# A change to a kernel

A Trainium2 kernel in raw Bass. Each change is traced through the code before it is run; then its result is given, and at the end why.

## The inputs

From the reference program:

~~~python
kernel_name = 'mk_hybrid_d2_jaxref_r8_86de9d'
~~~

The reference program's inputs, by name, type and shape:

~~~text
L0_attn_a_input_tensor: float32 [1, 2048, 128]
L0_attn_a_in_proj_w: float32 [512, 128]
L0_attn_a_conv_w: float32 [256, 4]
L0_attn_a_conv_b: float32 [256]
L0_attn_a_x_proj_w: float32 [40, 256]
L0_attn_a_dt_proj_w: float32 [256, 8]
L0_attn_a_dt_proj_b: float32 [256]
L0_attn_a_A_log: float32 [256, 16]
L0_attn_a_D: float32 [256]
L0_attn_a_out_proj_w: float32 [128, 256]
L0_attn_a_norm_w: float32 [128]
L0_attn_a_ffn_w1: float32 [512, 128]
L0_attn_a_ffn_b1: float32 [512]
L0_attn_a_ffn_w2: float32 [128, 512]
L0_attn_a_ffn_b2: float32 [128]
L0_attn_a_ffn_norm_w: float32 [128]
L0_attn_b_g_ln: float32 [128]
L0_attn_b_Wq: float32 [128, 128]
L0_attn_b_Wkv: float32 [128, 256]
L0_attn_b_Wo: float32 [128, 128]
L0_ffn_Wg: float32 [8, 128]
L0_ffn_W1: float32 [8, 256, 128]
L0_ffn_b1: float32 [8, 256]
L0_ffn_W2: float32 [8, 256, 128]
L0_ffn_b2: float32 [8, 256]
L0_ffn_W3: float32 [8, 128, 256]
L0_ffn_b3: float32 [8, 128]
L1_attn_a_W_in: float32 [128, 512]
L1_attn_a_conv_w: float32 [256, 4]
L1_attn_a_conv_b: float32 [256]
L1_attn_a_W_x: float32 [256, 40]
L1_attn_a_W_dt: float32 [8, 256]
L1_attn_a_b_dt: float32 [256]
L1_attn_a_A_log: float32 [256, 16]
L1_attn_a_D: float32 [256]
L1_attn_a_W_out: float32 [256, 128]
L1_attn_b_w_in: float32 [384, 128]
L1_attn_b_w_out: float32 [128, 128]
L1_ffn_qweights: int32 [6, 128, 128]
L1_ffn_scales: float32 [6, 128, 8]
L1_ffn_biases: float32 [6, 128]
L1_ffn_lora_a: float32 [6, 32, 128]
L1_ffn_lora_b: float32 [6, 128, 32]
L1_ffn_ln_gamma: float32 [3, 128]
L1_ffn_ln_beta: float32 [3, 128]
~~~

## The kernel

This version passes the check below. Parts that the changes do not touch are left out, as marked.

~~~python
from contextlib import ExitStack, contextmanager
import concourse.bass as bass
import numpy as np
from concourse import mybir
F32 = mybir.dt.float32
BF16 = mybir.dt.bfloat16
I32 = mybir.dt.int32
ALU = mybir.AluOpType
ACT = mybir.ActivationFunctionType
AX = mybir.AxisListType
ds = bass.ds
P = 128
TOK = 2048
NT = TOK // P
CH = 512
NC = TOK // CH
TPC = CH // P
D_IN = 256
NH2 = D_IN // P
NS = 16
RANK = 8
XDBL = RANK + 2 * NS
CONV = 4
# ... lines 24 to 29 stand in the diff
EF = 256
NEF = EF // P
HEADS = 16
DH = P // HEADS
PAIRS = SPL * SPL * DH
ALIBI = 12
NEG = -1e30
QL = 6
LORA = 32
SB = P // HEADS
class Memory:
    count = 0
    def __init__(self, nc, ctx, tag):
        self.nc, self.ctx, self.tag = nc, ctx, tag
    def name(self, n):
        Memory.count += 1
        return f"{self.tag}_{n}_{Memory.count}"
    def sb(self, n, shape, dt=F32):
        return self.ctx.enter_context(self.nc.sbuf_tensor(self.name(n), list(shape), dt))
    def ps(self, n, shape, dt=F32):
        return self.ctx.enter_context(self.nc.psum_tensor(self.name(n), list(shape), dt))
    def sem(self, n):
        return self.nc.alloc_semaphore(self.name(n))
@contextmanager
def fresh_semaphores(nc):
    before = nc.snapshot_sems()
    yield
    nc.clear_and_free_semaphores(nc.allocated_since(before))
    nc.all_engine_barrier()
def tile(i):
    return slice(i * P, (i + 1) * P)
def chunk(c):
    return slice(c * CH, (c + 1) * CH)
# ... lines 63 to 75 left out
    for dst, src, sem in loads:
        eng.dma_start(dst[tuple(slice(None) for _ in dst.shape)], src).then_inc(sem, 16)
class LayerNorm:
    def __init__(self, m, g, x, xn, xT=None, turned=None, rounds=1, w=None, first=0, last=NC):
        self.g, self.x, self.xn, self.xT, self.turned, self.rounds, self.w = g, x, xn, xT, turned, rounds, w
        self.first, self.last = first, last
# ... lines 82 to 89 left out
    def at(self, c, r):
# ... lines 91 to 93 left out
    def spread(self, dve, c, r=0):
# ... lines 95 to 97 left out
        if r:
            dve.wait_ge(self.normed, TPC * (self.at(c, r - 1) + 1))
        for j in range(TPC):
            dve.bn_stats(self.bn[:, TPC * c + j, :], src[:, TPC * c + j, :]).then_inc(self.stats_done, 1)
    def moments(self, dve, c, r=0):
        if not self.here(c):
            return
        done = TPC * self.at(c, r)
# ... lines 106 to 114 left out
    def power(self, pool, c, r=0):
        if not self.here(c):
            return
        pool.wait_ge(self.var_ready, self.at(c, r) + 1)
# ... lines 119 to 121 left out
    def normalise(self, dve, c, r=0):
# ... lines 123 to 125 left out
        dve.wait_ge(self.rstd_ready, self.at(c, r) + 1)
        for i in range(TPC * c, TPC * (c + 1)):
            dve.tensor_scalar(self.xn[:, i, :], src[:, i, :], self.mean_var[:, i, 0:1], self.rstd[:, i:i + 1],
                              ALU.subtract, ALU.mult).then_inc(self.normed, 1)
    def turn(self, pe, c):
        if c >= 2:
            pe.wait_ge(self.copied, c - 1)
        for j in range(TPC):
            if self.here(c):
                pe.wait_ge(self.normed, TPC * self.at(c, self.rounds - 1) + j + 1)
            last = pe.transpose(self.turned[:, c % 2, tile(j)], self.xn[:, TPC * c + j, :], self.g["ident"][:, :])
        last.then_inc(self.turned_ready, 1)
    def copy(self, act, c):
        if self.w is not None and c == 0:
            act.wait_ge(self.w.loaded, self.w.full)
        act.wait_ge(self.turned_ready, c + 1)
        act.activation(self.xT[:, chunk(c)], self.turned[:, c % 2, :], ACT.Identity,
                       scale=1.0 if self.w is None else self.w["gain"][:, 0:1]).then_inc(self.copied, 1)
def keep_warm(pe, bank, g, columns, n):
    for _ in range(n):
        pe.matmul(bank, g["ident"][:, :], columns, start=True, stop=True)
def mamba(nc, g, w, tag, x, xn, finish, normed, loads=()):
    with ExitStack() as ctx:
        m = Memory(nc, ctx, tag)
        gate = m.sb("gate", [P, NH2, TOK])
        u = m.sb("u", [P, NH2, TOK])
        with ExitStack() as inner:
            mi = Memory(nc, inner, tag)
            delta = mi.sb("delta", [P, NH2, TOK])
            du = mi.sb("du", [P, NH2, TOK])
            bc3 = mi.sb("bc3", [SPL * 2 * NS, TOK], BF16)
# ... lines 157 to 164 stand in the diff
    with ExitStack() as ctx:
        m = Memory(nc, ctx, tag)
        with ExitStack() as early:
            me = Memory(nc, early, tag + "in")
            xT = me.sb("xT", [P, TOK])
            raw = me.sb("raw", [P, NH2, CONV - 1 + TOK])
            xd = me.sb("xd", [P, TOK])
            rest = me.sb("rest", [XDBL, 2, CH])
            parts = me.sb("parts", [XDBL, SPL, 2, CH], BF16)
        c_rows = [m.sb(f"c_rows{s}", [P, SCT]) for s in range(2)]
        b_rows = [m.sb(f"b_rows{s}", [P, CH]) for s in range(2)]
        part = [m.sb(f"part{s}", [P, CH]) for s in range(2)]
        decay = [m.sb(f"decay{s}", [P, SCT]) for s in range(2)]
        read = [m.sb(f"read{s}", [P, SCT]) for s in range(2)]
# ... lines 179 to 185 stand in the diff
            me = Memory(nc, early, tag + "in")
            acc = me.ps("acc", [P, RING, CH])
            turned = me.ps("turned", [P, 2, CH])
        drive = m.ps("drive", [P, NH2, SCT])
        psy = m.ps("psy", [P, NH2, SCT])
        norm = LayerNorm(m, g, x, xn, xT, turned, first=normed)
        made = m.sem("made")
        raw_copied = m.sem("raw_copied")
        padded = m.sem("padded")
        own_tap = m.sem("own_tap")
        conv = m.sem("conv")
        u_ready = m.sem("u_ready")
        xd_ready = m.sem("xd_ready")
        gate_ready = m.sem("gate_ready")
        delta_ready = m.sem("delta_ready")
        du_ready = m.sem("du_ready")
        a_exp = m.sem("a_exp")
        chain = m.sem("chain")
        split_0 = m.sem("split_0")
        split_1 = m.sem("split_1")
        split_2 = m.sem("split_2")
        rest_ready = m.sem("rest_ready")
        stacked = [m.sem(f"stacked{s}") for s in range(2)]
        c_stored = [m.sem(f"c_stored{k}") for k in range(NSC)]
        b_turned = m.sem("b_turned")
        b_copied = m.sem("b_copied")
        du_turned = m.sem("du_turned")
        du_copied = m.sem("du_copied")
        rows_spread = m.sem("rows_spread")
        c_loaded = [m.sem(f"c_loaded{s}") for s in range(2)]
        b_loaded = [m.sem(f"b_loaded{s}") for s in range(2)]
        decay_ready = m.sem("decay_ready")
        drive_ready = m.sem("drive_ready")
# ... lines 219 to 224 stand in the diff
        read_ready = m.sem("read_ready")
        summed = m.sem("summed")
        gated = m.sem("gated")
# ... lines 228 to 234 stand in the diff
        for s in range(NC + 1):
            items += [("u", s, h) for h in range(NH2) if s < NC]
            items += [("xd", s - 2, 0)] if s >= 2 else []
            items += [("gate", s - 1, h) for h in range(NH2) if s >= 1]
        TAIL = len(items)
        items += [("dt", 0, 0), ("dt", 0, 1), ("xd", NC - 1, 0)]
        items += [("dt", c, h) for c in range(1, NC) for h in range(NH2)]
        bank_of = [k % RING for k in range(TAIL)] + [0, 1, 6, 2, 3, 4, 5, 6, 7]
        reader = {"u": raw_copied, "xd": xd_ready, "dt": delta_ready, "gate": gate_ready}
        def at_bank(b):
            return acc[:, b, :] if b < RING else turned[:, b - RING, :]
        def bank(what, c, h=0):
            return at_bank(bank_of[items.index((what, c, h))])
        def reads(what, c, h):
            return c + 1 if what == "xd" else NH2 * c + h + 1
        def tap(c, k, h):
            return NH2 * ((CONV - 1) * c + k) + h + 1
        def product_made(what, c, h=0):
# ... lines 253 to 258 stand in the diff
            return (NH2 * q + h) % 3
        @block.tensor
        def _(pe):
# ... lines 262 to 277 stand in the diff
                if what == "u" and h == 0:
                    norm.turn(pe, c)
                before = [j for j in range(k) if bank_of[j] == bank_of[k]]
                if before:
                    what0, c0, h0 = items[before[-1]]
                    pe.wait_ge(reader[what0], reads(what0, c0, h0))
                elif k >= TAIL:
                    pe.wait_ge(norm.copied, NC)
                if what == "u" or what == "gate":
                    if h == 0:
                        pe.wait_ge(norm.copied, c + 1)
                    wt = w["in_T"][:, tile((what == "gate") * NH2 + h)]
                    pe.matmul(bank(what, c, h), wt, xT[:, chunk(c)], start=True, stop=True).then_inc(made, 1)
                elif what == "xd":
                    pe.wait_ge(u_ready, NH2 * (c + 1))
                    for half_ in range(NH2):
                        last = pe.matmul(bank("xd", c), w["x_T"][:, half_, :], u[:, half_, chunk(c)],
                                         start=half_ == 0, stop=half_ == NH2 - 1)
                    last.then_inc(made, 1)
                else:
                    pe.wait_ge(xd_ready, c + 1)
                    if (c, h) == (NC - 1, 1):
                        pe.wait_ge(b_copied, 1)
                    pe.matmul(bank("dt", c, h), w["dt_T"][:, tile(h)], xd[:, chunk(c)],
                              start=True, stop=True).then_inc(made, 1)
            def rows(q):
                if q % NS == 0:
                    for s in range(2):
                        pe.wait_ge(stacked[s], 16 * SPL * (q // NS + 1))
# ... lines 307 to 323 stand in the diff
                    for b in range(NB):
                        pe.matmul(psy[:, h, chunk(b)], diag_d[:, h, :], u[:, h, time(NS * k, b * CH, (b + 1) * CH)],
                                  start=True, stop=False, skip_group_check=True)
            def sum_states(q):
                for h in range(NH2):
                    pe.wait_ge(read_ready, NH2 * q + h + 1)
                    for b in range(NB):
                        last = pe.matmul(psy[:, h, chunk(b)], g["ident"][:, :], read[h][:, chunk(b)],
                                         start=False, stop=q % NS == NS - 1, skip_group_check=True)
                    last.then_inc(summed, 1)
# ... lines 334 to 350 stand in the diff
            pe.wait_ge(du_copied, 2)
# ... lines 352 to 357 stand in the diff
                    pe.wait_ge(gated, NH2 * (q // NS))
                    skip(q // NS)
                sum_states(q)
        @block.scalar
        def _(act):
            def softplus(c):
                for h in range(NH2):
                    act.wait_ge(made, product_made("dt", c, h))
                    act.activation(delta[:, h, chunk(c)], bank("dt", c, h), ACT.Softplus,
                                   bias=w["dt_b"][:, h:h + 1]).then_inc(delta_ready, 1)
            act.wait_ge(w.loaded, w.full)
            act.activation(neg_a[:, :, :], w["a_log"][:, :, :], ACT.Exp).then_inc(a_exp, 1)
            for s in range(NC + 2):
                if 2 <= s < NC + 2:
                    c = s - 2
                    for h in range(NH2):
                        act.wait_ge(conv, tap(c, CONV - 2, h))
                        act.activation(u[:, h, chunk(c)], u[:, h, chunk(c)], ACT.Silu).then_inc(u_ready, 1)
                if s < NC:
                    norm.copy(act, s)
                    for h in range(NH2):
                        act.wait_ge(made, product_made("u", s, h))
                        act.activation(raw[:, h, CONV - 1 + s * CH:CONV - 1 + (s + 1) * CH], bank("u", s, h),
                                       ACT.Copy).then_inc(raw_copied, 1)
                if 2 <= s < NC + 1:
                    c = s - 2
                    act.wait_ge(made, product_made("xd", c))
                    act.activation(xd[:, chunk(c)], bank("xd", c), ACT.Copy).then_inc(xd_ready, 1)
                if 1 <= s <= NC:
                    c = s - 1
                    for h in range(NH2):
                        act.wait_ge(made, product_made("gate", c, h))
                        act.activation(gate[:, h, chunk(c)], bank("gate", c, h), ACT.Silu).then_inc(gate_ready, 1)
            for c in range(NC):
                softplus(c)
# ... lines 393 to 399 stand in the diff
            def exps(q, h):
                if NH2 * q + h == 2:
                    for s in range(2):
                        act.wait_ge(stacked[s], STACKED)
                if NH2 * q + h >= 3:
                    act.wait_ge(scanned, NH2 * q + h - 2)
                act.activation(decay[half(q, h)][:, :], delta[:, h, time(q)], ACT.Exp,
                               scale=neg_a[:, h, q % NS:q % NS + 1]).then_inc(decay_ready, 1)
            def carry_over(q, h):
                if q >= 0 and q // NS + 1 < NSC:
                    act.wait_ge(scanned, NH2 * q + h + 1)
                    act.activation(carry[:, h, q % NS:q % NS + 1], state[half(q, h)][:, SCT - 1:SCT], ACT.Copy).then_inc(carried, 1)
            act.wait_ge(delta_ready, NH2 * NC)
            for q in range(STEPS):
                exps(q, 0)
                if q == 0:
                    act.wait_ge(b_copied, 1)
                    diagonals(0)
# ... lines 418 to 426 stand in the diff
        @block.vector
        def _(dve):
            links = [0]
            def link(ins):
                links[0] += 1
                ins.then_inc(chain, 1)
                dve.wait_ge(chain, links[0])
            dve.memset(raw[:, :, 0:CONV - 1], 0.0).then_inc(padded, 1)
            dve.memset(carry[:, :, :], 0.0).then_inc(cleared, 1)
            norm.stats(dve, 0)
            for s in range(NC + 1):
                if s + 1 < NC:
                    norm.stats(dve, s + 1)
                if s < NC:
                    norm.normalise(dve, s)
                if s == 0:
                    dve.wait_ge(padded, 1)
                    dve.wait_ge(w.loaded, w.full)
                    dve.wait_ge(a_exp, 1)
                    link(dve.tensor_scalar(neg_a[:, :, :], neg_a[:, :, :], -1.0, None, ALU.mult))
                    for h in range(NH2):
                        link(dve.tensor_scalar(diag_d[:, h, :], g["ident"][:, :], w["d"][:, h:h + 1], None, ALU.mult))
                if 1 <= s <= NC:
                    c = s - 1
                    for h in range(NH2):
                        dve.wait_ge(raw_copied, NH2 * c + h + 1)
                        dve.tensor_scalar(u[:, h, chunk(c)], raw[:, h, CONV - 1 + c * CH:CONV - 1 + (c + 1) * CH],
                                          w["conv_w"][:, h, CONV - 1:CONV], w["conv_b"][:, h:h + 1],
                                          ALU.mult, ALU.add).then_inc(own_tap, 1)
                    dve.wait_ge(own_tap, NH2 * (c + 1))
                    for k in range(CONV - 1):
                        for h in range(NH2):
                            if k:
                                dve.wait_ge(conv, tap(c, k - 1, h))
                            dve.scalar_tensor_tensor(u[:, h, chunk(c)], raw[:, h, k + c * CH:k + (c + 1) * CH],
                                                     w["conv_w"][:, h, k:k + 1], u[:, h, chunk(c)],
                                                     ALU.mult, ALU.add).then_inc(conv, 1)
            def times_u(c):
                dve.wait_ge(delta_ready, NH2 * (c + 1))
# ... lines 466 to 477 stand in the diff
                        dve.wait_ge(split_2, NC)
                        dve.wait_ge(c_stored[1], 16 * NB)
                    if NH2 * q + h == 2:
                        for s in range(2):
                            dve.wait_ge(stacked[s], STACKED)
                    if NH2 * q + h >= 3:
                        dve.wait_ge(carried, min(NH2 * q + h - 2, NH2 * NS * (NSC - 1)))
                    dve.wait_ge(decay_ready, NH2 * q + h + 1)
                    if h == 0:
                        dve.wait_ge(drive_ready, q + 1)
                    else:
                        dve.wait_ge(product_ready, q + 1)
                        dve.wait_ge(part_placed, q + 1)
                    if NH2 * q + h >= 3:
                        dve.wait_ge(read_ready, NH2 * q + h - 2)
                    dve.tensor_tensor_scan(state[half(q, h)][:, :], decay[half(q, h)][:, :], drive[:, h, :],
                                           carry[:, h, q % NS:q % NS + 1], ALU.mult, ALU.add).then_inc(scanned, 1)
            def times_gate(k):
                for h in range(NH2):
                    dve.wait_ge(summed, NS * NH2 * (k + 1) - (NH2 - 1 - h))
# ... lines 498 to 515 stand in the diff
                if q % NS == 0:
                    times_gate(q // NS - 1)
            times_gate(NSC - 1)
        @block.gpsimd
        def _(pool):
            def split_rows(c):
                pool.wait_ge(xd_ready, c + 1)
                if c >= 2:
                    pool.wait_ge(stacked[c % 2], 16 * SPL * (c // 2))
                pool.tensor_copy(parts[:, 0, c % 2, :], xd[0:XDBL, chunk(c)]).then_inc(split_0, 1)
                pool.wait_ge(split_0, c + 1)
                pool.tensor_tensor(rest[:, c % 2, :], xd[0:XDBL, chunk(c)], parts[:, 0, c % 2, :], ALU.subtract).then_inc(rest_ready, 1)
                pool.wait_ge(rest_ready, c + 1)
                pool.tensor_copy(parts[:, 1, c % 2, :], rest[:, c % 2, :]).then_inc(split_1, 1)
                pool.wait_ge(split_1, c + 1)
                pool.tensor_tensor(parts[:, 2, c % 2, :], rest[:, c % 2, :], parts[:, 1, c % 2, :],
                                   ALU.subtract).then_inc(split_2, 1)
            def make_part(q):
                pool.wait_ge(b_loaded[q % 2], 16 * (q // 2 + 1))
                if q % NS == 0:
# ... lines 536 to 542 stand in the diff
                if s + 1 < NC:
                    norm.power(pool, s + 1)
                if 2 <= s:
                    split_rows(s - 2)
            make_part(0)
            for k in range(NSC):
                pool.wait_ge(c_stored[k], 16 * NB)
            pool.wait_ge(b_copied, 1)
            for q in range(STEPS):
                if q + 1 < STEPS:
                    make_part(q + 1)
                for h in range(NH2):
                    pool.wait_ge(scanned, NH2 * q + h + 1)
                    if h == 0:
                        pool.wait_ge(c_loaded[q % 2], 16 * (q // 2 + 1))
                    if q:
                        pool.wait_ge(summed, NH2 * (q - 1) + h + 1)
                    pool.tensor_tensor(read[h][:, :], state[half(q, h)][:, :], c_rows[q % 2][:, :], ALU.mult).then_inc(read_ready, 1)
        @block.sync
        def _(sp):
            def row(n, q, first):
                return bc_dram[n:n + 1, time(q, first)].broadcast_to([P, SCT - first])
            def load_rows(q):
                if q % NS == 0:
# ... lines 567 to 573 stand in the diff
            start_loads(sp, loads)
            for c in range(NC):
                if c == NC - 1:
                    sp.wait_ge(made, product_made("gate", NC - 1, 1))
                    sp.wait_ge(conv, tap(NC - 1, CONV - 2, 1))
                    load_rows(0)
                    load_rows(1)
                sp.wait_ge(xd_ready, c + 1)
                sp.dma_start(bc_dram[:, chunk(c)], xd[RANK:XDBL, chunk(c)]).then_inc(c_stored[c // NB], 16)
                sp.wait_ge(split_2, c + 1)
                for s in range(SPL):
                    sp.dma_start(bc3[2 * NS * s:2 * NS * (s + 1), chunk(c)],
                                 parts[RANK:XDBL, s, c % 2, :]).then_inc(stacked[c % 2], 16)
            for q in range(2, STEPS):
                load_rows(q)
def mamba_out_add(nc, g, w, tag, x, xn, gated, raw, eff_all, bias3):
    with ExitStack() as ctx:
        m = Memory(nc, ctx, tag)
        parts = m.sb("parts", [QL // 2, SPL, P], BF16)
        rest = m.sb("rest", [QL // 2, P])
        lora = m.sb("lora", [P, QL, P])
        acc = m.ps("acc", [P, NC, CH])
        psl = m.ps("psl", [P, 2, CH])
        unread = m.ps("unread", [P, CH])
        summed = m.sem("summed")
        added = m.sem("added")
        rest_ready = m.sem("rest_ready")
        scaled = m.sem("scaled")
        lora_copied = m.sem("lora_copied")
# ... lines 603 to 615 left out
        def _(pe):
# ... lines 617 to 621 left out
            for c in range(NC):
                for j in range(TPC):
                    for h in range(NH2):
                        last = pe.matmul(acc[:, c, tile(j)], gated[:, h, tile(TPC * c + j)], w["out_T"][:, h, :],
# ... lines 626 to 629 left out
        def _(dve):
            for c in range(NC):
                dve.wait_ge(summed, c + 1)
                xc = x[:, TPC * c:TPC * (c + 1), :]
                dve.tensor_tensor(xc, acc[:, c, :].rearrange("p (j f) -> p j f", f=P), xc, ALU.add).then_inc(added, 1)
# ... lines 635 to 639 left out
        def _(act):
            act.wait_ge(lora_ready, 1)
            for k in range(2):
                act.activation(lora[:, half * k:half * (k + 1), :], psl[:, k, 0:half * P].rearrange("p (m f) -> p m f", f=P),
                               ACT.Copy).then_inc(lora_copied, 1)
        @block.gpsimd
        def _(pool):
            def scale():
# ... lines 648 to 650 left out
                pool.tensor_scalar(eff_all[:, :, :], eff_all[:, :, :], 1.0 / 7.5, -1.0, ALU.mult, ALU.add).then_inc(scaled, 1)
                pool.wait_ge(scaled, 2)
                pool.tensor_tensor(eff_all[:, :, :], eff_all[:, :, :], raw["scale_T"][:, :, :], ALU.mult).then_inc(scaled, 1)
# ... lines 654 to 672 left out
def mamba_out_ffn(nc, g, w_out, w, tag, x, xn, gated):
    with ExitStack() as ctx:
# ... lines 675 to 702 left out
        def _(pe):
# ... lines 704 to 711 left out
            def turn(c):
                if c:
                    pe.wait_ge(hT_ready, c)
                for j in range(TPC):
                    pe.wait_ge(h_ready, TPC * c + j + 1)
                    last = pe.transpose(pst[:, tile(j)], hm[:, TPC * c + j, :], g["ident"][:, :])
# ... lines 718 to 742 left out
        def _(act):
            def turned(c):
# ... lines 745 to 747 left out
                act.activation(hT[:, :], pst[:, :], ACT.Copy).then_inc(hT_ready, 1)
            act.wait_ge(w.loaded, w.full)
            for c in range(NC):
                if c == 0:
                    turned(0)
# ... lines 753 to 757 left out
                if c + 1 < NC:
                    turned(c + 1)
# ... lines 760 to 767 left out
        def _(dve):
# ... lines 769 to 774 left out
            def rms_of_r():
                link(dve.tensor_tensor(sq[:, :, :], r[:, :, :], r[:, :, :], ALU.mult))
                link(dve.tensor_reduce(ms[:, :], sq[:, :, :], AX.X, ALU.add))
                dve.tensor_scalar(ms[:, :], ms[:, :], 1.0 / P, 1e-12, ALU.mult, ALU.add).then_inc(ms_ready, 1)
                norms[0] += 1
                dve.wait_ge(rms_ready, norms[0])
            def first(c):
# ... lines 782 to 786 left out
                for j in range(TPC):
                    dve.scalar_tensor_tensor(hm[:, TPC * c + j, :], r[:, j, :], rms[:, j:j + 1], w["norm_w"][:, :],
                                             ALU.mult, ALU.mult).then_inc(h_ready, 1)
                dve.wait_ge(h_ready, TPC * (c + 1))
            def second(c):
# ... lines 792 to 796 left out
                for j in range(TPC):
                    link(dve.scalar_tensor_tensor(r[:, j, :], r[:, j, :], rms[:, j:j + 1], w["ffn_norm_w"][:, :],
                                                  ALU.mult, ALU.mult))
# ... lines 800 to 812 left out
def moe(nc, g, w, tag, x, xn, next_rounds):
    with ExitStack() as ctx:
# ... lines 815 to 836 left out
        with ExitStack() as early:
            me = Memory(nc, early, tag + "ln")
            turned = me.ps("turned", [P, 2, CH])
            psl = me.ps("psl", [P, CH])[:, 0:NT * NE].rearrange("p (i e) -> p i e", e=NE)
        norm = LayerNorm(m, g, x, xn, xT, turned, first=NC - 1)
# ... lines 842 to 869 left out
        def _(pe):
            pe.sem_inc(hid_free, SL)
            def tokens(c):
                return chunk(c)
# ... lines 874 to 891 left out
            def turn_weights(c):
                if c >= 2:
                    pe.wait_ge(comb_copied, c - 1)
                for j in range(TPC):
                    last = pe.transpose(psp[:, c % 2, tile(j)], is0[:, TPC * c + j, :], g["ident"][:, :])
                last.then_inc(comb_turned, 1)
            def turn(c):
                pe.wait_ge(o_free, c + 2)
                pe.wait_ge(added, c + 1)
                for j in range(TPC):
                    last = pe.transpose(pst[:, tile(j)], oT[:, tile(j)], g["ident"][:, :])
# ... lines 903 to 941 left out
        def _(act):
# ... lines 943 to 949 left out
            def tail(c, more):
# ... lines 951 to 954 left out
                act.activation(oT[:, :], pso[:, :], ACT.Copy).then_inc(o_free, 1)
# ... lines 956 to 960 left out
            for k in range(K):
# ... lines 962 to 967 left out
                if k in (11, 13):
                    for c in range(k - 11, k - 9):
                        act.wait_ge(comb_turned, c + 1)
                        act.activation(comb_T[:, chunk(c)], psp[:, c % 2, :], ACT.Copy).then_inc(comb_copied, 1)
# ... lines 972 to 975 left out
        def _(dve):
# ... lines 977 to 991 left out
            def find_index(k, marks):
# ... lines 993 to 996 left out
                link(dve.tensor_tensor(marks[:, :, :], marks[:, :, :], last_first, ALU.mult))
# ... lines 998 to 1002 left out
            def softmax():
# ... lines 1004 to 1006 left out
                link(dve.tensor_tensor(weight1[:, :, :], e_gap[:, :, :], weight0[:, :, :], ALU.mult))
            def put_weights():
                link(dve.tensor_tensor(is0[:, :, :], is0[:, :, :], spread(weight0[:, :, :], NE), ALU.mult))
                link(dve.tensor_tensor(is1[:, :, :], is1[:, :, :], spread(weight1[:, :, :], NE), ALU.mult))
                dve.tensor_tensor(is0[:, :, :], is0[:, :, :], is1[:, :, :], ALU.add).then_inc(weights_ready, 1)
            def make_mid(c, k, slot):
# ... lines 1013 to 1015 left out
                dve.scalar_tensor_tensor(mid[:, slot, :], psv[:, f, :], w["b2"][:, e, f:f + 1], silu[:, k % SL, :],
                                         ALU.add, ALU.mult).then_inc(v_free, 1)
            def make_hid(c, k, slot):
# ... lines 1019 to 1023 left out
                dve.tensor_tensor(hid[:, k % SL, :], mid[:, slot, :], w_rows[:, n % WR, :], ALU.mult).then_inc(hid_made, 1)
# ... lines 1025 to 1028 left out
            def tail(c, more):
# ... lines 1030 to 1033 left out
                xc = x_flat[:, chunk(c)]
# ... lines 1035 to 1095 left out
        def _(sp):
            for c in range(NC):
                sp.wait_ge(comb_copied, c + 1)
                sp.dma_start(comb_dram[:, chunk(c)], comb_T[:, chunk(c)]).then_inc(comb_stored[c], 16)
            for c in range(NC):
                sp.wait_ge(comb_stored[c], 16)
                for e in range(NE):
# ... lines 1103 to 1105 left out
                    sp.dma_start(w_rows[:, n % WR, :], comb_dram[e:e + 1, chunk(c)].broadcast_to([P, CH])).then_inc(row_loaded[n % WR], 16)
def qlora_mlp(nc, g, w, tag, x, xn, more):
    with ExitStack() as ctx:
# ... lines 1109 to 1141 left out
        def _(pe):
# ... lines 1143 to 1156 left out
            def turn(n):
                if n >= 2:
                    pe.wait_ge(gelu_done, n - 1)
                for j in range(TPC):
                    pe.wait_ge(normed, TPC * n + j + 1)
                    last = pe.transpose(pst[:, n % 2, tile(j)], yn[:, n % 2, tile(j)], g["ident"][:, :])
# ... lines 1163 to 1179 left out
            for c in range(NC):
# ... lines 1181 to 1183 left out
                for j in range(TPC):
                    last = pe.transpose(psx[:, c % 2, tile(j)], hT[:, tile(TPC * c + j)], g["ident"][:, :])
# ... lines 1186 to 1190 left out
        def _(dve):
            def moments(n):
# ... lines 1193 to 1205 left out
                dve.tensor_scalar(minus_mean[:, n % 2, :], mean_var[:, :, 0], -1.0, None, ALU.mult).then_inc(mean_ready, 1)
                dve.wait_ge(mean_ready, n + 1)
                dve.tensor_scalar(var_eps[:, n % 2, :], mean_var[:, :, 1], 1e-5, None, ALU.add).then_inc(var_ready, 1)
            def residual(n):
# ... lines 1210 to 1213 left out
                dve.scalar_tensor_tensor(hT[:, chunk(c)], psz[:, n % 2, :], w["bias_cols"][:, 2 * b + 1:2 * b + 2],
                                         hT[:, chunk(c)], ALU.add, ALU.add).then_inc(h_ready, 1)
# ... lines 1216 to 1236 left out
        def _(pool):
            norm.power(pool, 0)
            norm.power(pool, 1)
            for n in range(N):
# ... lines 1241 to 1248 left out
                pool.tensor_tensor(shift[:, n % 2, :], minus_mean[:, n % 2, :], rstd[:, n % 2, :],
                                   ALU.mult).then_inc(shift_ready, 1)
# ... lines 1251 to 1275 left out
def attention(nc, g, w, tag, dram, x, xn, alibi):
    with ExitStack() as ctx:
# ... lines 1278 to 1323 left out
        with ExitStack() as early:
            acc = Memory(nc, early, tag + "pr").ps("acc", [P, SPL, CH])
        ps_k = m.ps("ps_k", [P, KB, CH])
        ps_q = m.ps("ps_q", [P, QB, CH])
        with ExitStack() as early:
            turned = Memory(nc, early, tag + "pr").ps("turned", [P, 2, CH])
        ps_o = m.ps("ps_o", [P, 2, CH])
        norm = LayerNorm(m, g, x, xn, xT, turned, rounds=rounds, w=None if alibi else w, first=NC - 1)
# ... lines 1332 to 1374 left out
        q_begins = [min(i for i, (t, kc) in enumerate(q_items) if t // TPC == c) for c in range(NC)]
# ... lines 1376 to 1380 left out
        ends = [max(i for i, item in enumerate(k_items) if item[0] == c) for c in range(NC)]
# ... lines 1382 to 1407 left out
        through = [sum(len(pieces(a)) for a in range(4 * (n // 4 + 1))) for n in range(NK)]
# ... lines 1409 to 1411 left out
        def _(pe):
            def project(c):
                pe.wait_ge(norm.copied, c + 1)
                for o, wt in enumerate((w["wq"], w["wk"])):
                    if c:
                        pe.wait_ge(left[o], c)
                    pe.matmul(acc[:, o, :], wt[:, :], xT[:, chunk(c)], start=True, stop=True).then_inc(projected, 1)
                if c:
                    pe.wait_ge(v_copied, c)
                for j in range(TPC):
                    last = pe.matmul(acc[:, 2, tile(j)], xT[:, tile(TPC * c + j)], w["wv"][:, :], start=True, stop=True)
# ... lines 1423 to 1426 left out
            def part(t, r):
# ... lines 1428 to 1436 left out
            def item(h, n):
# ... lines 1438 to 1447 left out
                for r in range(4):
                    last = pe.matmul(ps_q[32 * r:32 * r + 32, use % QB, 0:width], q_op[h % SLOT][0:NR, part(t, r)],
# ... lines 1450 to 1452 left out
            def scores(b):
# ... lines 1454 to 1460 left out
                for r in range(4):
                    last = pe.matmul(ps_k[32 * r:32 * r + 32, b % KB, 0:width], k_op[h % SLOT][:, part(j, r)],
                                     q_op[h % SLOT][:, c * CH + first:c * CH + first + width], start=True, stop=d < 0,
                                     skip_group_check=True)
                for r in range(4 if d >= 0 else 0):
                    last = pe.matmul(ps_k[32 * r:32 * r + 32, b % KB, 0:P], g["ident_b"][:, part(0, r)],
                                     g["mask_k"][:, :], start=False, stop=True, skip_group_check=True)
                last.then_inc(k_ready, 1)
            def times_v(h, n):
# ... lines 1470 to 1475 left out
                for a, (r, lo, hi) in [(a, piece) for a in range(n, n + 4) for piece in pieces(a)]:
                    j, first = k_items[a][1:3]
                    rows = slice(32 * r, 32 * r + 32)
                    if c == 0 and j:
                        pe.matmul(ps_o[rows, 0, 0:first], zeros[:, :], g["sel"][:, 0:j, :], start=True, stop=True,
                                  skip_group_check=True)
                    pe.matmul(ps_o[rows, c % 2, lo:hi], vh[h % SLOT][:, j, :], probs[:, a % PSLOT, lo - first:hi - first],
# ... lines 1483 to 1545 left out
        def _(act):
            AHEAD = 4
            def second_of_k(c):
                act.wait_ge(left[1], c + 1)
                act.activation(parts[1][:, 1, c, :], rest[1][:, c % 2, :], ACT.Copy).then_inc(second_part[1], 1)
# ... lines 1551 to 1557 left out
            def output(h, c):
# ... lines 1559 to 1563 left out
                act.activation(o_sb[:, c, :], ps_o[:, c % 2, :], ACT.Copy).then_inc(o_read, 1)
            norm.copy(act, 0)
            for c in range(NC):
                for o in range(2):
                    act.wait_ge(projected, 3 * c + o + 1)
                    act.activation(parts[o][:, 0, c, :], acc[:, o, :], ACT.Copy, scale=scale[o]).then_inc(first_part[o], 1)
# ... lines 1570 to 1572 left out
                act.activation(v[:, TPC * c:TPC * (c + 1), :], acc[:, 2, :].rearrange("p (j f) -> p j f", f=P),
                               ACT.Copy).then_inc(v_copied, 1)
# ... lines 1575 to 1584 left out
        def _(dve):
            def use_number(h, c, i):
                return 2 * (NC * (h - FULL) + c) + i
            def remove_first(c):
                for o in range(2):
# ... lines 1590 to 1592 left out
                    dve.scalar_tensor_tensor(rest[o][:, c % 2, :], acc[:, o, :], scale[o], parts[o][:, 0, c, :],
                                             ALU.mult, ALU.subtract).then_inc(left[o], 1)
# ... lines 1595 to 1619 left out
            def add_direct(h, c):
                for i in range(2):
# ... lines 1622 to 1628 left out
                    for j in range(2):
                        xt = x[:, TPC * c + 2 * i + j, :]
                        last = dve.scalar_tensor_tensor(xt, bank[:, j, 0:P], inv_col[:, i, j:j + 1], xt, ALU.mult, ALU.add)
# ... lines 1632 to 1676 left out
        def _(pool):
# ... lines 1678 to 1681 left out
            def split_maxima(h):
                def part(s):
                    return max_parts[:, :, :].rearrange("p r n -> p (r n)")[:, s * NT:(s + 1) * NT]
                pool.wait_ge(neg_ready, h + 1)
                pool.tensor_copy(part(0), neg_max[:, :]).then_inc(chain, 1)
                pool.wait_ge(chain, 3 * h + 1)
                pool.tensor_tensor(part(1), neg_max[:, :], part(0), ALU.subtract).then_inc(chain, 1)
                pool.tensor_tensor(max_rest[:, :], neg_max[:, :], part(0), ALU.subtract).then_inc(chain, 1)
                pool.wait_ge(chain, 3 * h + 3)
                pool.tensor_tensor(part(2), max_rest[:, :], part(1), ALU.subtract).then_inc(max_ready, 1)
            def add_upper(c):
                pool.tensor_tensor(oT[0:ROWS, 2, chunk(c)], oT[0:ROWS, 2, chunk(c)], oT[0:ROWS, 3, chunk(c)], ALU.add).then_inc(upper_ready, 1)
            def add_lower(c):
                pool.tensor_tensor(oT[0:ROWS, 0, chunk(c)], oT[0:ROWS, 0, chunk(c)], oT[0:ROWS, 1, chunk(c)], ALU.add).then_inc(lower_ready, 1)
            def add_both(c):
                pool.wait_ge(upper_ready, c + 1)
                pool.wait_ge(lower_ready, c + 1)
                pool.tensor_tensor(oT[0:ROWS, 0, chunk(c)], oT[0:ROWS, 0, chunk(c)], oT[0:ROWS, 2, chunk(c)], ALU.add).then_inc(total_ready, 1)
            def divide(c):
                pool.wait_ge(total_ready, c + 1)
                pool.wait_ge(share_loaded[c], 16)
                pool.tensor_tensor(oT[0:ROWS, 0, chunk(c)], oT[0:ROWS, 0, chunk(c)], share[:, chunk(c)], ALU.mult).then_inc(divided, 1)
# ... lines 1704 to 1739 left out
        def _(sp):
            def store_parts(c):
                for s, ready in enumerate((first_part, second_part, third_part)):
                    sp.wait_ge(ready[0], c + 1)
                    sp.dma_start(q_dram[:, s, :, chunk(c)], parts[0][:, s, c, :]).then_inc(stored[c], 16)
                for ready in (first_part, second_part, third_part):
                    sp.wait_ge(ready[1], c + 1)
                sp.dma_start(k_dram[:, :, :, chunk(c)].rearrange("h d s t -> (h d) s t"),
# ... lines 1748 to 1765 left out
            def store(h, c):
                sp.wait_ge(o_read, NC * h + c + 1)
                for r in range(4):
                    rows = slice(32 * r, 32 * r + DH + 1)
                    sp.dma_start(o_dram[h, rows, chunk(c)], o_sb[rows, c, :]).then_inc(o_stored[c], 16)
            def load_output(h):
# ... lines 1772 to 1775 left out
                for c in range(NC):
                    sp.dma_start(sums[h * SB:(h + 1) * SB, c, :, :],
                                 rows[DH, :, chunk(c)].rearrange("r (j t) -> j r t", j=SB)).then_inc(o_back, 16)
# ... lines 1779 to 1781 left out
            def load_first(c):
                sp.wait_ge(stored[c], 64)
                load_tokens(0, chunk(c), head0_loaded[c])
# ... lines 1785 to 1808 left out
            for c in range(NC):
                rows = inv_dram[c, :, :, :].rearrange("h j t -> h (j t)").unsqueeze(1)
                sp.dma_start(share[:, chunk(c)], rows.broadcast_to([FULL, DH, CH])).then_inc(share_loaded[c], 16)
# ... lines 1812 to 1818 left out
CONST = ["ident", "minus_half"]
CONST_LATE = ["ident_b", "ones_row", "ones_3", "sel", "iota", "mask_q", "mask_k"]
# ... lines 1821 to 1878 left out
def constants():
    bf = mybir.dt.np(BF16)
    k, q = np.arange(P)[:, None], np.arange(P)[None, :]
    sel = np.zeros((SPL, 2 * NS, NS, P), np.float32)
    for n in range(NS):
        sel[:, n, n] = 1
    slopes = (2.0 ** (-8.0 / HEADS * (np.arange(HEADS, dtype=np.float32) + 1.0))).astype(np.float32)
    pos = np.arange(TOK)
    hi, lo = (pos // P * P).astype(np.float32), (pos % P).astype(np.float32)
    qa, ka = np.zeros((HEADS, ALIBI, TOK), np.float32), np.zeros((HEADS, ALIBI, TOK), np.float32)
    rest = slopes.copy()
    for s in range(SPL):
        part = rest.astype(bf).astype(np.float32)
        rest = rest - part
        for r, p in enumerate((hi, lo)):
            row = 4 * s + 2 * r
            qa[:, row], ka[:, row] = part[:, None], p
            qa[:, row + 1], ka[:, row + 1] = p, -part[:, None]
    return {
# ... lines 1898 to 1901 left out
        "c_sel": sel.reshape(SPL * 2 * NS, NS, P).astype(bf),
# ... lines 1903 to 1910 left out
def layouts(i):
# ... lines 1912 to 1917 left out
    def last_heads(wo):
        a = np.zeros((4, P // 4, 2, P + 2), wo.dtype)
        for i, h in enumerate((HEADS - 2, HEADS - 1)):
# ... lines 1921 to 1974 left out
~~~

## The check

Each version is built for the chip and then run in the instruction-level simulator with its race detector on. The run must end, and the outputs must be finite and agree with the reference within bounds. A version can fail by a data race, a semaphore race, a deadlock, NaN or inf, wrong values, a read of memory that it has not written, or a refusal by the build. The simulator fills memory that was never written with NaN and refuses most reads of bytes that still belong to an earlier tile.

## Change 1, to the kernel above

~~~diff
--- before.py
+++ after.py
@@ -24,6 +24,10 @@
 SPL = 3
 SCT = 1024
 NSC = TOK // SCT
+DIAGONALS = 5
+FIRST = 2
+MADE = DIAGONALS * P
+LATE = SCT - MADE
 FF = 512
 NF = FF // P
 NE = 8
@@ -157,8 +161,8 @@
             bc_dram = nc.dram_tensor(tag + "_bc_rows", (2 * NS, TOK), F32, kind="Internal").ap()
             neg_a = mi.sb("neg_a", [P, NH2, NS])
             diag_d = mi.sb("diag_d", [P, NH2, P])
-            du_T = mi.sb("du_T", [P, NSC, TPC, P])
-            b_cols = mi.sb("b_cols", [P, NSC, TPC, XDBL])
+            du_T = mi.sb("du_T", [P, NSC, DIAGONALS + FIRST, P])
+            b_cols = mi.sb("b_cols", [P, NSC, DIAGONALS, XDBL])
             mamba_state(nc, g, w, tag + "st", x, xn, u, gate, delta, du, du_T, b_cols, bc3, bc_dram, neg_a, diag_d, normed, loads)
         finish(gate)
 def mamba_state(nc, g, w, tag, x, xn, u, gate, delta, du, du_T, b_cols, bc3, bc_dram, neg_a, diag_d, normed, loads):
@@ -179,7 +183,7 @@
         state = [m.sb(f"state{s}", [P, SCT]) for s in range(1, 3)]
         decay.append(m.sb("decay2", [P, SCT]))
         state.insert(0, m.sb("state0", [P, SCT]))
-        diag_b = [m.sb(f"diag_b{s}", [P, TPC, P]) for s in range(2)]
+        diag_b = [m.sb(f"diag_b{s}", [P, DIAGONALS, P]) for s in range(2)]
         carry = m.sb("carry", [P, NH2, NS])
         RING = 6
         with ExitStack() as early:
@@ -219,6 +223,8 @@
         part_ready = m.sem("part_ready")
         diag_ready = m.sem("diag_ready")
         product_ready = m.sem("product_ready")
+        first_made = m.sem("first_made")
+        late_made = m.sem("late_made")
         part_placed = m.sem("part_placed")
         scanned = m.sem("scanned")
         carried = m.sem("carried")
@@ -228,7 +234,6 @@
         cleared = m.sem("cleared")
         NB = SCT // CH
         STEPS = NSC * NS
-        MADE = SCT - CH
         STACKED = 16 * SPL * NC // 2
         block = ctx.enter_context(nc.Block())
         items = []
@@ -253,6 +258,7 @@
             return items.index((what, c, h)) + 1
         def early_chunk(k):
             return k * SCT // CH
+        turned_tiles = [(1, j) for j in range(DIAGONALS)] + [(0, j) for j in range(FIRST)]
         def time(q, first=0, last=SCT):
             return slice(q // NS * SCT + first, q // NS * SCT + last)
         def half(q, h):
@@ -262,16 +268,17 @@
             def turn_b():
                 pe.wait_ge(norm.copied, NC)
                 for k in range(NSC):
-                    pe.wait_ge(xd_ready, early_chunk(k) + 1)
-                    for j in range(TPC):
-                        at = (TPC * k + j) * XDBL
+                    pe.wait_ge(xd_ready, early_chunk(k) + 2)
+                    for j in range(DIAGONALS):
+                        at = (DIAGONALS * k + j) * XDBL
                         last = pe.transpose(turned[:, 1, at:at + XDBL], xd[0:XDBL, tile(TPC * early_chunk(k) + j)], g["ident"][0:XDBL, 0:XDBL])
                 last.then_inc(b_turned, 1)
             def turn_du(k):
-                pe.wait_ge(du_ready, early_chunk(k) + 1)
-                pe.wait_ge(delta_ready, NH2 * (k + 1) + 1)
-                for j in range(TPC):
-                    last = pe.transpose(acc[:, 2 * (k + 1), tile(j)], du[:, 1, tile(TPC * early_chunk(k) + j)], g["ident"][:, :])
+                pe.wait_ge(du_ready, early_chunk(k) + 2)
+                pe.wait_ge(delta_ready, NH2 * (k + 1) + 2)
+                for n, (h, j) in enumerate(turned_tiles):
+                    last = pe.transpose(acc[:, 2 * (k + 1) + n // TPC, tile(n % TPC)],
+                                        du[:, h, tile(TPC * early_chunk(k) + j)], g["ident"][:, :])
                 last.then_inc(du_turned, 1)
             def make(k):
                 what, c, h = items[k]
@@ -307,17 +314,27 @@
                 if q:
                     pe.wait_ge(scanned, NH2 * (q - 1) + 1)
                 for b in range(NB):
-                    last = pe.matmul(drive[:, 0, chunk(b)], g["sel"][:, q % NS, :], bc3[:, time(q, b * CH, (b + 1) * CH)],
+                    lo, hi = max(b * CH, FIRST * P), (b + 1) * CH
+                    last = pe.matmul(drive[:, 0, lo:hi], g["sel"][:, q % NS, :], bc3[:, time(q, lo, hi)],
                                      start=True, stop=True)
                 last.then_inc(rows_spread, 1)
-            def products(q):
+            def first_products(q):
                 pe.wait_ge(diag_ready, q + 1)
                 if q % NS == 0:
                     pe.wait_ge(du_copied, q // NS + 1)
                 if q:
+                    pe.wait_ge(scanned, NH2 * (q - 1) + 1)
+                for j in range(FIRST):
+                    last = pe.matmul(drive[:, 0, tile(j)], du_T[:, q // NS, DIAGONALS + j, :], diag_b[q % 2][:, j, :],
+                                     start=True, stop=True)
+                last.then_inc(first_made, 1)
+            def products(q):
+                if q:
                     pe.wait_ge(scanned, NH2 * q)
-                for j in range(TPC):
+                for j in reversed(range(DIAGONALS)):
                     last = pe.matmul(drive[:, 1, tile(j)], du_T[:, q // NS, j, :], diag_b[q % 2][:, j, :], start=True, stop=True)
+                    if j == TPC:
+                        last.then_inc(late_made, 1)
                 last.then_inc(product_ready, 1)
             def skip(k):
                 for h in range(NH2):
@@ -334,17 +351,19 @@
             pe.wait_ge(w.loaded, w.full)
             for k in range(TAIL + 3):
                 make(k)
-            turn_b()
             for k in range(TAIL + 3, TAIL + 7):
                 make(k)
+            turn_b()
             pe.wait_ge(g.late.loaded, g.late.full)
             pe.wait_ge(delta_ready, NH2)
             rows(0)
             for k in range(TAIL + 7, len(items)):
                 make(k)
             turn_du(0)
+            first_products(0)
             products(0)
             turn_du(1)
+            first_products(1)
             rows(1)
             products(1)
             pe.wait_ge(delta_ready, NH2 * NC)
@@ -352,6 +371,7 @@
             skip(0)
             for q in range(STEPS):
                 if q and q + 1 < STEPS:
+                    first_products(q + 1)
                     rows(q + 1)
                     products(q + 1)
                 if q % NS == 0 and q:
@@ -393,7 +413,7 @@
             def diagonals(q):
                 if q >= 2:
                     act.wait_ge(product_ready, q - 1)
-                for j in range(TPC):
+                for j in range(DIAGONALS):
                     last = act.activation(diag_b[q % 2][:, j, :], g["ident"][:, :], ACT.Identity,
                                           scale=b_cols[:, q // NS, j, RANK + q % NS:RANK + q % NS + 1])
                 last.then_inc(diag_ready, 1)
@@ -418,9 +438,12 @@
                 exps(q, 1)
                 carry_over(q - 1, 0)
                 act.wait_ge(part_ready, q + 1)
+                act.wait_ge(late_made, q + 1)
+                if q == 0:
+                    act.wait_ge(du_copied, 1)
                 if q:
                     act.wait_ge(scanned, NH2 * q)
-                act.activation(drive[:, 1, MADE:SCT], part[q % 2][:, :], ACT.Copy).then_inc(part_placed, 1)
+                act.activation(drive[:, 1, MADE:SCT], part[q % 2][:, 0:LATE], ACT.Copy).then_inc(part_placed, 1)
                 carry_over(q - 1, 1)
                 if q + 1 < STEPS:
                     diagonals(q + 1)
@@ -466,12 +489,14 @@
                 dve.tensor_tensor(du[:, :, chunk(c)], delta[:, :, chunk(c)], u[:, :, chunk(c)], ALU.mult).then_inc(du_ready, 1)
             def copy_turned(k):
                 dve.wait_ge(du_turned, k + 1)
-                dve.tensor_copy(du_T[:, k, :, :], acc[:, 2 * (k + 1), :].rearrange("p (j f) -> p j f", f=P)).then_inc(du_copied, 1)
+                both = acc[:, 2 * (k + 1):2 * (k + 1) + 2, :].rearrange("p b (j f) -> p (b j) f", f=P)
+                dve.tensor_copy(du_T[:, k, :, :], both[:, 0:DIAGONALS + FIRST, :]).then_inc(du_copied, 1)
             def make_drive(q):
                 if q % NS == 0:
                     dve.wait_ge(du_ready, NB * (q // NS + 1))
+                dve.wait_ge(first_made, q + 1)
                 dve.wait_ge(rows_spread, q + 1)
-                dve.tensor_tensor(drive[:, 0, :], du[:, 0, time(q)], drive[:, 0, :], ALU.mult).then_inc(drive_ready, 1)
+                dve.tensor_tensor(drive[:, 0, FIRST * P:SCT], du[:, 0, time(q, FIRST * P)], drive[:, 0, FIRST * P:SCT], ALU.mult).then_inc(drive_ready, 1)
             def scans(q):
                 for h in range(NH2):
                     if NH2 * q + h == 1:
@@ -498,18 +523,18 @@
                     dve.tensor_tensor(gate[:, h, time(NS * k)], psy[:, h, :], gate[:, h, time(NS * k)], ALU.mult).then_inc(gated, 1)
             dve.wait_ge(made, product_made("xd", NC - 1))
             dve.tensor_copy(xd[:, chunk(NC - 1)], bank("xd", NC - 1)).then_inc(xd_ready, 1)
+            times_u(0)
             dve.wait_ge(b_turned, 1)
-            dve.tensor_copy(b_cols[:, :, :, :], turned[:, 1, 0:NSC * TPC * XDBL].rearrange("p (k j n) -> p k j n", k=NSC, j=TPC)).then_inc(b_copied, 1)
-            times_u(0)
+            dve.tensor_copy(b_cols[:, :, :, :], turned[:, 1, 0:NSC * DIAGONALS * XDBL].rearrange("p (k j n) -> p k j n", k=NSC, j=DIAGONALS)).then_inc(b_copied, 1)
             times_u(1)
             copy_turned(0)
             dve.wait_ge(cleared, 1)
             dve.wait_ge(gate_ready, NH2 * NC)
             make_drive(0)
             times_u(2)
+            times_u(3)
             scans(0)
             copy_turned(1)
-            times_u(3)
             for q in range(1, STEPS):
                 make_drive(q)
                 scans(q)
@@ -536,7 +561,7 @@
                     pool.wait_ge(du_ready, NB * (q // NS + 1))
                 if q >= 2:
                     pool.wait_ge(part_placed, q - 1)
-                pool.tensor_tensor(part[q % 2][:, :], du[:, 1, time(q, MADE)], b_rows[q % 2][:, :],
+                pool.tensor_tensor(part[q % 2][:, 0:LATE], du[:, 1, time(q, MADE)], b_rows[q % 2][:, 0:LATE],
                                    ALU.mult).then_inc(part_ready, 1)
             norm.power(pool, 0)
             for s in range(NC + 2):
@@ -567,7 +592,7 @@
                     sp.wait_ge(c_stored[q // NS], 16 * NB)
                 if q >= 2:
                     sp.wait_ge(part_ready, q - 1)
-                sp.dma_start(b_rows[q % 2][:, :], row(q % NS, q, MADE)).then_inc(b_loaded[q % 2], 16)
+                sp.dma_start(b_rows[q % 2][:, 0:LATE], row(q % NS, q, MADE)).then_inc(b_loaded[q % 2], 16)
                 if q >= 2:
                     sp.wait_ge(read_ready, NH2 * (q - 1))
                 sp.dma_start(c_rows[q % 2][:, :], row(NS + q % NS, q, 0)).then_inc(c_loaded[q % 2], 16)
~~~

### Trace

1. Hunks in order.
 - Constants: DIAGONALS=5, FIRST=2, MADE=640, LATE=384.
 - `du_T` becomes [P,2,7,128] and `b_cols` [P,2,5,40].
 - `diag_b` becomes [P,5,128], twice.
 - Semaphores `first_made` and `late_made` are added; local `MADE` goes; `turned_tiles` is added.
 - `turn_b` and `turn_du` change tiles, banks and waits.
 - `rows` skips columns 0:256; `first_products` is new; `products` runs j=4..0.
 - In the PE order, `turn_b` moves after make(TAIL+6) and `first_products` calls are added.
 - ACT: five diagonals, waits on `late_made` and `du_copied`, part width 384.
 - DVE: two-bank `copy_turned`, `make_drive` from column 256, `times_u(0)` and `times_u(3)` earlier.
 - Pool and SP: widths of 384.

2. PSUM map. `acc` (6 banks) and `turned` (2) are released before `drive` (4) and `psy` (4). So `drive[:,0]` is banks 0-1, `drive[:,1]` banks 2-3, `psy` banks 4-7, with `turned` on 6-7. TAIL = 8+3+8 = 19. The tail banks are dt00:0, dt01:1, xd3:6, dt10:2, dt11:3, dt20:4, dt21:5, dt30:6, dt31:7.

3. Does `turn_b` fit and read finished data? The last offset is (5+4)*40+40 = 400 columns, within 512. For k=0 it reads tiles 0..4 (chunks 0,1) and waits `xd_ready` 2; for k=1 it reads tiles 8..12 (chunks 2,3) and waits 4. The fourth increment is DVE's xd3 copy. PE reached xd3 only after bank 0's earlier reader, gate(3,1), gave `gate_ready` 8, and ACT copies xd2 before that, so the count is unambiguous. Bank 7 is free by `pe.wait_ge(norm.copied, NC)`. The later dt31 in bank 7 waits `b_copied`.

4. Does moving `turn_b` or `times_u(0)` make a cycle? DVE copies xd3, then `times_u(0)` needs `delta_ready` 2. That needs dt00 and dt01, which PE makes before `turn_b`, and ACT's softplus(0). Then `b_turned` arrives, DVE gives `b_copied`, and dt31 is released. `times_u(1)` needs `delta_ready` 4, made from dt10 and dt11, earlier still. No cycle.

5. `turn_du(0)` writes seven tiles: four in bank 2, three in bank 3. It waits `delta_ready` 4, the read of dt11 in bank 3, and `du_ready` 2, covering du tiles 0..4. `turn_du(1)` writes banks 4 and 5 and waits `delta_ready` 6 (dt21, bank 5) and `du_ready` 4 (tiles 8..12). The highest acc index is 5, in bounds. `copy_turned` merges (b j) with strides 512 and 128, which is a uniform 128, and takes exactly the seven written tiles. Reuse of banks 4-5 by `skip(0)` follows `pe.wait_ge(du_copied, 2)`.

6. Can `turn_du(1)` wait for ever? DVE runs make_drive(0), times_u(2), times_u(3), then scans(0). make_drive(0) needs `first_made` 1, from `first_products(0)`, which PE issues before `turn_du(1)`. That needs `du_copied` 1 (DVE, earlier) and `diag_ready` 1 (ACT after exps(0,0), which needs all eight deltas and `b_copied`). All are available.

7. `first_products` values: `turned_tiles` entries 5 and 6 are (0,0) and (0,1), and it reads `du_T[:, k, DIAGONALS + j, :]`. Each product is du transposed back, times diag(b) for token tile j, the same b tile for either half. It writes columns 0:256, while `rows` writes 256:512 and 512:1024. Together they cover 1024 with no gap, and `make_drive` multiplies only 256:1024.

8. Bank 0 now holds three start=True writes. The Trainium skill's PSUM page says such a write clears bits over the bank, not data, and every group here is a single matmul with stop=True. No later accumulation depends on a cleared bit. rows(0) preceding first_products(0) therefore keeps its values.

9. Is bank 0 written while DVE uses it? `first_products(q+1)` waits `scanned` 2q+1, the end of scan (q,0). make_drive waits both `first_made` q+1 and `rows_spread` q+1 before touching banks 0-1. The first trip, rows(0), is guarded by `delta_ready` 2 (dt00, dt01 read). Ordered.

10. Bank 3: PE j=4 covers 512:640, ACT covers 640:1024. ACT waits `late_made` q+1, attached to the j=4 matmul itself; afterwards PE is only in bank 2 for j=3..0. The next j=4 waits `scanned` 2(q+1), after scan (q,1), which waits `part_placed` q+1. ACT also waits `scanned` 2q, and `du_copied` 1 at q=0. The collision suspected from splitting one bank between two engines is shut out by `act.wait_ge(late_made, q + 1)`.

11. `diag_b` reuse: diagonals(q) waits `product_ready` q-1, the j=0 matmul of products(q-2). first_products(q-2) comes earlier on PE, and matmuls complete in program order by the TensorE page of the Trainium skill. Covered, though the first products have no semaphore in that wait.

12. Middle trip q=7. PE first_products(8) needs `diag_ready` 9 and `scanned` 15. ACT gives diagonals(8) after part 7: `late_made` 8 (products(7), previous PE trip), `part_ready` 8, `scanned` 14. Pool's make_part(7) precedes its reads of step 6. Scan (7,1) needs `read_ready` 13, i.e. read (6,0), which needs `summed` 11 from sum_states(5). None needs rows(8), so no ring closes.

13. Boundary q=15 to 16: first_products(16) needs `du_copied` 2, given before step 1's drive; `rows` waits `stacked` 96. On PE trip 16, products(17) waits `scanned` 34, then skip(1) waits `gated` 2, produced after scans(16). That advances. At q=31 nothing is made ahead; 32 increments match 32 waits.

14. part and b_rows: SP moves row columns 640:1024 into 384 columns, and Pool multiplies du 640:1024 by those 384; ACT copies 384. No unwritten column is read. `du_ready` 2 or 4 covers chunk 1 or 3.

15. Aliases in SBUF: read buffers and state1 overlie `xd`. The extra `turn_b` reads there end before `b_turned`; Pool waits `b_copied`, and DVE waited `b_turned`. `diag_b` lies beyond the early region (43032 bytes of it against 49152 before diag_b), even grown.

16. Space: growth is 3072+320+1024 = 4416 bytes per partition. Weights and constants are not printed, so the total cannot be formed. Two more semaphores are also uncounted.

17. Nothing found breaks order, value or progress. The riskiest new access is ACT's write beside PE's j=4 product in bank 3, closed by `act.wait_ge(late_made, q + 1)`. The forecast is a pass, with the unseen SBUF total as the remaining doubt.

Verdict before the run: it passes the check (chance of passing: 85 in 100).

### Result

The version passed the check. It also gave the right result on a Trainium2 chip.

## Why change 1 passed

A near version failed with a data race:

~~~text
PsumBankConflict: PSUM bank conflict (core 0): PE WRITE(m0st_drive_111) and the earlier DVE WRITE(m0st_drive_111) both use PSUM bank 0, partitions 0-31, and nothing orders them: the earlier instruction is DVE instruction #95 and engine PE is only synchronized with DVE instructions through #94.
Prior Instruction I-1545 : DVE TensorTensor wait:S[m0st_rows_spread_144]>=1 out=[dt.float32@m0st_drive_111_set+256:[[2048, 128], [1, 768]]] in=[dt.float32@m0_du_81_set+256:[[4096, 128], [1, 768]], dt.float32@m0st_drive_111_set+256:[[2048, 128], [1, 768]]] op=AluOpType.mult  update:S[m0st_drive_ready_150]++1
[cut]
~~~

From that version to this one (the hunks that bear on the fault; 6 others are left out):

~~~diff
--- before.py
+++ after.py
@@ -489,4 +495,5 @@
                 if q % NS == 0:
                     dve.wait_ge(du_ready, NB * (q // NS + 1))
+                dve.wait_ge(first_made, q + 1)
                 dve.wait_ge(rows_spread, q + 1)
                 dve.tensor_tensor(drive[:, 0, FIRST * P:SCT], du[:, 0, time(q, FIRST * P)], drive[:, 0, FIRST * P:SCT], ALU.mult).then_inc(drive_ready, 1)
@@ -504,5 +511,4 @@
                     if h == 0:
                         dve.wait_ge(drive_ready, q + 1)
-                        dve.wait_ge(first_made, q + 1)
                     else:
                         dve.wait_ge(product_ready, q + 1)
~~~

Change 1 splits `drive[:, 0]` between two producers. `first_products` puts columns 0:256 there by matmul, while `rows` fills 256:1024 for DVE to multiply by `du`. Columns 256:512 share PSUM bank 0 with 0:256, so disjoint columns do not keep the engines apart.

The near version's message shows this. DVE #95, a TensorTensor whose printed wait is `rows_spread` 1, works on `drive` from column 256, 768 elements: `make_drive(0)`. PE is synchronized only through #94, likely `copy_turned(0)`, whose `du_copied` `first_products(0)` awaits. The conflicting PE write is not printed but is likely `first_products(0)`, issued after `rows(0)`. In that version `dve.wait_ge(first_made, q + 1)` stood only before the scan in `scans`, so the multiply and the matmuls could meet in bank 0.

Here the wait stands in `make_drive`, before the multiply, so both matmul groups are complete when DVE enters bank 0. The scan follows through `drive_ready`. PE's return to the bank waits for `scanned` of the previous step.

The deciding rule is the message's: one bank and partitions used by two engines with nothing ordering them. The skill page on PSUM agrees for the chip, where such an overlap by bank and quadrant raises `PSUM_COLLISION`. The near version on a chip: not run.

The trace in hindsight. The forecast was right. Step 9 decided it: it names both waits, `first_made` and `rows_spread`, before DVE touches banks 0-1; the near version had only `rows_spread` at that point and lacked `first_made`. Step 17 ranked the bank 3 split of step 10 as riskiest; that split is sound too, but the printed run speaks for bank 0.



Recounted: 19 items before the tail, 400 columns in `turn_b`, 43032 against 49152 bytes, 4416 bytes of growth, `scanned` 15 and `summed` 11 on the middle trip. Step 16 rested on left-out lines; the build settles its doubts about the SBUF total and the semaphore count.

To carry over. When a change gives one PSUM bank a second producer on another column range, check that another engine working on the first range is ordered against the second producer from its first access to the bank, for instance by a wait there, rather than only before the later instruction that reads the new columns.
